# A change to a kernel

A Trainium2 kernel in raw Bass. Each change is traced through the code before it is run; then its result is given, and at the end why.

## The reference

~~~python
import numpy as np
import jax
import jax.numpy as jnp
def _softmax(x, axis=-1):
    return jax.nn.softmax(x, axis=axis)
def _gelu(x):
    return jax.nn.gelu(x, approximate=True)
def _silu(x):
    return jax.nn.silu(x)
def _sigmoid(x):
    return jax.nn.sigmoid(x)
def _layernorm(x, axis=-1, eps=1e-05):
    m = jnp.mean(x, axis=axis, keepdims=True)
    v = jnp.var(x, axis=axis, keepdims=True)
    return (x - m) / jnp.sqrt(v + eps)
def _scatter_add(tgt, idx, src, axis=0):
    return tgt.at[idx].add(src)
def _segment_sum(src, seg, n):
    return jax.ops.segment_sum(src, seg, n)
kernel_name = 'mk_cond_resid_d1_seqx_r2_4806c4'
def setup_inputs(seed: int=0):
    np.random.seed(seed)
    _w = jnp.asarray
    def _rec_inputs():
        import jax
        import jax.numpy as jnp
        _rk = jax.random.key(seed)
        x = 0.000341 + 1 * jax.random.normal(jax.random.fold_in(_rk, 1), (4, 1024, 512), jnp.float32)
        _lenS = 1024 - jax.random.randint(jax.random.fold_in(_rk, 7), (4,), 0, max(1, 1024 // 4) + 1, jnp.int32)
        _lenS2 = 1024 - jax.random.randint(jax.random.fold_in(_rk, 8), (4,), 0, max(1, 1024 // 4) + 1, jnp.int32)
        cond_512 = -0.003599 + 1.01223 * jax.random.normal(jax.random.fold_in(_rk, 11), (4, 256), jnp.float32)
        return (x, cond_512)
    x, cond_512 = _rec_inputs()
    def _L0_cond_setup():
        import jax, jax.numpy as jnp
        import numpy as np
        B, L, D = (8, 1024, 512)
        key = jax.random.key(seed)
        k0, k1, k2, k3 = jax.random.split(key, 4)
        hidden0 = jax.random.normal(k0, (B, D // 2), dtype=jnp.float32)
        hidden1 = jax.random.normal(k1, (B, D // 2), dtype=jnp.float32)
        x = jax.random.normal(k2, (B, L, D), dtype=jnp.float32)
        W = jax.random.normal(k3, (3 * D, D), dtype=jnp.float32) * (1.0 / np.sqrt(3 * D))
        b = jnp.zeros((D,), dtype=jnp.float32)
        return {'hidden0': hidden0, 'hidden1': hidden1, 'x': x, 'W': W, 'b': b}
    _L0_cond_all = _L0_cond_setup()
    _L0_cond_in = {k: v for k, v in _L0_cond_all.items() if k in ('W', 'b')}
    del _L0_cond_all
    return {'x': x, 'cond_512': cond_512, 'L0_cond_W': _L0_cond_in['W'], 'L0_cond_b': _L0_cond_in['b']}
def reference(x, cond_512, L0_cond_W, L0_cond_b):
    import jax
    import jax.numpy as jnp
    def _L0_cond_ref(hidden0, hidden1, x, W, b):
        import jax, jax.numpy as jnp
        import numpy as np
        B, L, D = (8, 1024, 512)
        hidden = jnp.concatenate([hidden0, hidden1], axis=-1)
        x_mean = jnp.mean(x, axis=1, keepdims=True)
        ones_L = jnp.ones((1, L, 1), dtype=x.dtype)
        fused = jnp.concatenate([x, x_mean * ones_L, hidden[:, None, :] * ones_L], axis=-1)
        relation = jax.nn.relu(jnp.einsum('bld,do->blo', fused, W) + b)
        return relation
    x = x + _L0_cond_ref(cond_512, cond_512, x, L0_cond_W, L0_cond_b)
    return x
_drawn_inputs = setup_inputs
def setup_inputs(seed=0):
    import zlib
    import numpy as np
    out = dict(_drawn_inputs(seed))
    spreads = {'L0_cond_b': (0.0, 0.1)}
    factors = {}
    for name, (base, spread) in spreads.items():
        noise = np.random.default_rng([zlib.crc32(name.encode()), seed]).standard_normal(out[name].shape)
        drawn = base * np.exp(spread * noise) if base else spread * noise
        out[name] = jnp.asarray(drawn.astype(out[name].dtype))
    for name, factor in factors.items():
        out[name] = (out[name] * factor).astype(out[name].dtype)
    return out
~~~

## The kernel

This version passes the check below.

~~~python
from contextlib import ExitStack
import concourse.bass as bass
from concourse import mybir
F32 = mybir.dt.float32
F32R = mybir.dt.float32r
BF16 = mybir.dt.bfloat16
ALU = mybir.AluOpType
ACT = mybir.ActivationFunctionType
P = 128
Q = 32
NQ = P // Q
ORDER = (0, 2, 1, 3)
LOW, HIGH = (0, 1), (2, 3)
NL = 512
HL = NL // 2
LB = NL // Q
XT_BANKS = 2
Y_BANKS = 4
SLOTS = 4
RELU_RING = 8
BACK_RING = 4
WARM = 10
def build(nc, x, cond, w, bvec, out):
    B, L, D = x.shape
    C = cond.shape[1]
    NK = D // P
    H = L // NL
    G = B * H
    CK = C // P
    LAST = G - 1
    assert D == NK * P and D == NQ * NK * Q and H == 2 and w.shape == (3 * D, D) and 2 * C == D
    assert B == 4 and NK % XT_BANKS == 0 and NK == Y_BANKS == BACK_RING and RELU_RING == H * NK
    PARTS = ((0, P), (P, P), (2 * P, 2 * P))
    FIRST = ((0, 0), (0, 1), (0, 2), (1, 0), (1, 1), (0, 3), (1, 2), (1, 3)) + tuple((2, k) for k in range(NK))
    pieces = [(0, *PARTS[part], k) for part, k in FIRST]
    pieces += [(g, 0, NL, k) for g in range(1, G) for k in range(NK)]
    def pieces_to(g):
        return 0 if isinstance(g, int) and g == 0 else NK * g + NK * (len(PARTS) - 1)
    tiles = [(g, t) for g in range(1, LAST) for t in range(NK)]
    SAVED = NK + 2
    X_FROM, X_BEHIND = 1, 4
    def has_x_step(n, shift=0):
        return 0 <= n - X_FROM - shift < NK * (G - SLOTS)
    BIAS_FROM, RELU_FROM, X0_FROM = 4, 9, 9
    xv = x.rearrange("b (h lb lm) (j e) -> (b h) j lm lb e", h=H, lm=Q, j=NQ)
    ov = out.rearrange("b (h lb lm) (j e) -> (b h) j lm lb e", h=H, lm=Q, j=NQ)
    NR = NL // P
    x_rows = x.rearrange("b (h r p) o -> (b h) p r o", h=H, p=P)
    out_rows = out.rearrange("b (h r p) o -> (b h) p r o", h=H, p=P)
    wv = w[0:2 * D, :].rearrange("(s j k m) o -> s j m k o", s=2, j=NQ, m=Q)
    w3v = w[2 * D:3 * D, :].rearrange("(r p k) o -> r p k o", r=2, k=CK)
    cv = cond.rearrange("b (j e) -> j b e", j=NQ)
    bias_line = nc.dram_tensor("bias_line", [2, D], F32).ap()
    DVE_T = NK // 2
    W1_COUNT = [16 * 2] + [16] * (NK - 1)
    def by_tile(rows):
        return rows.rearrange("p (j t m) -> p t j m", j=NQ, t=NK)
    def as_tiles(rows):
        return rows.rearrange("p t (j m) -> p t j m", j=NQ)
    with ExitStack() as ctx:
        def sb(name, shape, dt=F32):
            return ctx.enter_context(nc.sbuf_tensor(name, shape, dt))
        def psum(name, shape):
            return ctx.enter_context(nc.psum_tensor(name, shape, F32))
        def sem(name):
            return ctx.enter_context(nc.semaphore(name))
        xa = sb("xa", [P, G, LB, P])
        w1 = sb("w1", [P, NK, D])
        w2 = sb("w2", [P, NK, D])
        w3 = sb("w3", [P, 2, CK, D])
        w2x = sb("w2x", [P, D])
        ones = sb("ones", [P, Q])
        w1h = sb("w1h", [P, NK, NK, P], F32R)
        w1l = sb("w1l", [P, NK, NK, P], F32R)
        xh = sb("xh", [P, SLOTS, NK, NL], F32R)
        xl = sb("xl", [P, SLOTS, NK, NL], F32R)
        relu_t = sb("relu_t", [P, RELU_RING, NL])
        back = sb("back", [P, BACK_RING, LB, Q])
        cond_c = sb("cond_c", [P, Q, CK])
        cond_t = sb("cond_t", [P, CK, Q])
        b_row = sb("b_row", [P, P])
        xsum = sb("xsum", [P, G + len(PARTS) - 1, NK])
        bsum = sb("bsum", [P, NK])
        last_bias = sb("last_bias", [P, D])
        two_rows = sb("two_rows", [P, P])
        two_rows_r = sb("two_rows_r", [P, P], F32R)
        last_hl = sb("last_hl", [P, D // 2], F32R)
        const_row = sb("const_row", [P, P])
        bias_row = sb("bias_row", [P, 2, P])
        bias = sb("bias", [P, B, NK, Q])
        warm = sb("warm", [P, NL], BF16)
        act_warm = sb("act_warm", [P, 1])
        ps_xt = psum("ps_xt", [P, XT_BANKS, NL])
        ps_y = psum("ps_y", [P, Y_BANKS, NL])
        ps_const = psum("ps_const", [P, NL])
        ps_mean = psum("ps_mean", [P, NL])
        x0_landed = [sem(f"x0_landed{h}") for h in range(len(PARTS))]
        x_landed = [sem(f"x_landed{g}") for g in range(G)]
        w1_landed = [sem(f"w1_landed{k}") for k in range(NK)]
        w2_landed, w3_landed = sem("w2_landed"), sem("w3_landed")
        cond_landed, b_landed = sem("cond_landed"), sem("b_landed")
        stored = sem("stored")
        warm_zeroed, cond_zeroed, ones_set = sem("warm_zeroed"), sem("cond_zeroed"), sem("ones_set")
        w1h_ready, w1h_rest_ready, w1l_ready = sem("w1h_ready"), sem("w1h_rest_ready"), sem("w1l_ready")
        cond_spread, const_summed, const_ready = sem("cond_spread"), sem("const_summed"), sem("const_ready")
        parts_summed, bsum_ready = sem("parts_summed"), sem("bsum_ready")
        w2x_step = sem("w2x_step")
        mean_done, bias_summed, bias_ready = sem("mean_done"), sem("bias_summed"), sem("bias_ready")
        xt_ready, xh_ready, xl_ready = sem("xt_ready"), sem("xh_ready"), sem("xl_ready")
        y_ready, y_free, relu_done = sem("y_ready"), sem("y_free"), sem("relu_done")
        turned_back, added = sem("turned_back"), sem("added")
        last_x_landed = sem("last_x_landed")
        bias_stored, last_bias_landed = sem("bias_stored"), sem("last_bias_landed")
        first_x_landed, first_biased = sem("first_x_landed"), sem("first_biased")
        first_relu_done, first_added = sem("first_relu_done"), sem("first_added")
        last_biased, last_added = sem("last_biased"), sem("last_added")
        rows_zeroed, rows_set, rows_ready = sem("rows_zeroed"), sem("rows_set"), sem("rows_ready")
        last_hi_ready, last_hl_ready = sem("last_hi_ready"), sem("last_hl_ready")
        def load_x0(eng, part, quadrants):
            l, nl = PARTS[part]
            lbs = slice(l // Q, (l + nl) // Q)
            for j in quadrants:
                eng.dma_start(xa[Q * j:Q * j + Q, 0, lbs], xv[0, j, :, lbs]).then_inc(x0_landed[part], 16)
        def load_x(eng, g, quadrants):
            for j in quadrants:
                eng.dma_start(xa[Q * j:Q * j + Q, g], xv[g, j]).then_inc(x_landed[g], 16)
        def load_w1(eng, k, first, end):
            eng.dma_start(w1[Q * first:Q * end, k], wv[0, first:end, :, k]).then_inc(w1_landed[k], 16)
        def load_w2(eng, k):
            eng.dma_start(w2[:, k], wv[1, :, :, k]).then_inc(w2_landed, 16)
        first_y = w1
        first_x = xa[:, 0].rearrange("p lb e -> p (lb e)").rearrange("p (r o) -> p r o", r=NR)
        last_x = w3[:].rearrange("p r k o -> p (r k) o")
        def store_last(eng, r, cols, added_steps):
            eng.wait_ge(last_added, added_steps)
            eng.dma_start(out_rows[LAST, :, r, cols], last_x[:, r, cols]).then_inc(stored, 16)
        block = ctx.enter_context(nc.Block())
        @block.sync
        def _(sp):
            load_x0(sp, 0, LOW)
            load_w1(sp, 0, 0, NQ // 2)
            load_x0(sp, 1, LOW)
            for k in range(1, NK):
                load_w1(sp, k, 0, NQ)
            load_x0(sp, 2, ORDER)
            load_x(sp, 1, ORDER)
            sp.wait_ge(cond_zeroed, 1)
            for j in range(NQ):
                sp.dma_start(cond_c[Q * j:Q * j + B], cv[j].rearrange("b (m k) -> b m k", k=CK)).then_inc(cond_landed, 16)
            load_x(sp, 2, ORDER)
            for k in range(NK):
                load_w2(sp, k)
            for j in range(NQ):
                sp.dma_start(b_row[Q * j:Q * j + Q], bvec[P * j:P * j + P].partition_broadcast(Q)).then_inc(b_landed, 16)
            load_x(sp, 3, ORDER)
            for r in range(2):
                sp.dma_start(w3[:, r], w3v[r]).then_inc(w3_landed, 16)
            load_x(sp, 4, ORDER)
            load_x(sp, 5, ORDER)
            sp.wait_ge(bias_summed, 1)
            for j in range(NQ):
                sp.dma_start(bias_line[0, P * j:P * j + P], bias_row[Q * j, 0]).then_inc(bias_stored, 16)
            load_x(sp, 6, ORDER)
            sp.wait_ge(bias_stored, 16 * NQ)
            sp.dma_start(last_bias[:], bias_line[0].partition_broadcast(P)).then_inc(last_bias_landed, 16)
            load_x(sp, 7, ORDER)
            sp.wait_ge(xt_ready, pieces_to(1))
            for r in range(NR):
                sp.dma_start(first_x[:, r], x_rows[0, :, r]).then_inc(first_x_landed, 16)
            sp.wait_ge(const_summed, 1)
            for r in range(NR):
                sp.dma_start(last_x[:, r], x_rows[LAST, :, r]).then_inc(last_x_landed, 16)
            for g in range(1, LAST):
                if g == LAST - 2:
                    sp.wait_ge(bias_summed, B)
                    for j in range(NQ):
                        sp.dma_start(bias_line[1, P * j:P * j + P], bias_row[Q * j + B - 1, 1]).then_inc(bias_stored, 16)
                    sp.wait_ge(bias_stored, 16 * 2 * NQ)
                    sp.wait_ge(first_biased, NR)
                    sp.dma_start(last_bias[:], bias_line[1].partition_broadcast(P)).then_inc(last_bias_landed, 16)
                sp.wait_ge(added, NK * g)
                for j in ORDER:
                    sp.dma_start(ov[g, j], xa[Q * j:Q * j + Q, g]).then_inc(stored, 16)
                if g == LAST - 4:
                    for r in range(NR):
                        sp.wait_ge(first_added, r + 1)
                        sp.dma_start(out_rows[0, :, r], first_x[:, r]).then_inc(stored, 16)
            for r in range(NR - 1):
                store_last(sp, r, slice(0, D), r + 1)
            store_last(sp, NR - 1, slice(D // 2, D), NR + 1)
            sp.wait_ge(stored, 16 * (NR + NQ * (LAST - 1) + NR + 1))
        @block.gpsimd
        def _(pool):
            nc.gpsimd.memset(cond_c[:], 0.0).then_inc(cond_zeroed, 1)
            for k in range(NK):
                pool.wait_ge(w1h_ready, k + 1)
                pool.wait_ge(w1h_rest_ready, k + 1)
                nc.gpsimd.tensor_tensor(as_tiles(w1l[:, k]), by_tile(w1[:, k]), as_tiles(w1h[:, k]),
                                        ALU.subtract).then_inc(w1l_ready, 1)
            def residual(g, t, n):
                pool.wait_ge(turned_back, n)
                rows = xa[:, g, :, Q * t:Q * t + Q]
                nc.gpsimd.tensor_tensor(rows, rows, back[:, t], ALU.add).then_inc(added, 1)
            for n, (g, t) in enumerate(tiles):
                residual(g, t, n + 1)
                r = n - BIAS_FROM
                if 0 <= r < NR:
                    pool.wait_ge(y_free, r + 1)
                    pool.wait_ge(last_bias_landed, 16)
                    nc.gpsimd.tensor_tensor(first_y[:, r], first_y[:, r], last_bias[:], ALU.add).then_inc(first_biased, 1)
                r = n - X0_FROM
                if 0 <= r < NR:
                    pool.wait_ge(first_relu_done, r + 1)
                    pool.wait_ge(first_x_landed, 16 * NR)
                    nc.gpsimd.tensor_tensor(first_x[:, r], first_x[:, r], first_y[:, r], ALU.add).then_inc(first_added, 1)
        @block.scalar
        def _(act):
            load_x0(act, 0, HIGH)
            act.wait_ge(ones_set, 1)
            nc.scalar.activation(act_warm[:], ones[:, 0:1], ACT.Relu)
            load_w1(act, 0, NQ // 2, NQ)
            load_x0(act, 1, HIGH)
            def w1_high(k):
                act.wait_ge(w1_landed[k], W1_COUNT[k])
                nc.scalar.activation(as_tiles(w1h[:, k])[:, 0:DVE_T], by_tile(w1[:, k])[:, 0:DVE_T], ACT.Copy).then_inc(w1h_ready, 1)
            def x_high(n):
                g, l, nl, k = pieces[n]
                part = g + len(PARTS) - 1 if g else min(l // P, len(PARTS) - 1)
                act.wait_ge(xt_ready, n + 1)
                nc.scalar.activation(xh[:, g % SLOTS, k, l:l + nl], ps_xt[:, n % XT_BANKS, 0:nl], ACT.Copy,
                                     accum_out=xsum[:, part, k:k + 1]).then_inc(xh_ready, 1)
            def save_first(r):
                act.wait_ge(y_ready, r + 1)
                act.wait_ge(w1l_ready, r + 1)
                nc.scalar.activation(first_y[:, r].rearrange("p (j t m) -> p t j m", j=NQ, t=NK),
                                     ps_y[:, r].rearrange("p (t j m) -> p t j m", t=NK, j=NQ), ACT.Copy).then_inc(y_free, 1)
            def save(n):
                act.wait_ge(y_ready, NK + n + 1)
                nc.scalar.activation(relu_t[:, n], ps_y[:, tiles[n][1]], ACT.Copy).then_inc(y_free, 1)
            def relu(n):
                g, t = tiles[n]
                products, slot = ps_y[:, t], n % RELU_RING
                if n < SAVED:
                    act.wait_ge(y_free, NK + n + 1)
                    products = relu_t[:, slot]
                else:
                    act.wait_ge(y_ready, NK + n + 1)
                    if n >= RELU_RING:
                        act.wait_ge(turned_back, n + 1 - RELU_RING)
                if n == 0 or (g % H == 0 and t == 0):
                    act.wait_ge(bias_ready, g // H + 1)
                nc.scalar.activation(relu_t[:, slot], products, ACT.Relu,
                                     bias=bias[:, g // H, t, g // H:g // H + 1]).then_inc(relu_done if n < SAVED else y_free, 1)
            x_high(0)
            w1_high(0)
            for n in range(1, 5):
                x_high(n)
            w1_high(1)
            x_high(5)
            x_high(6)
            w1_high(2)
            x_high(7)
            w1_high(3)
            x_high(8)
            x_high(9)
            save_first(0)
            x_high(10)
            save_first(1)
            x_high(11)
            n_x = pieces_to(1)
            x_high(n_x)
            x_high(n_x + 1)
            save_first(2)
            save_first(3)
            x_high(n_x + 2)
            x_high(n_x + 3)
            n_x = pieces_to(H)
            x_high(n_x)
            x_high(n_x + 1)
            save(0)
            save(1)
            x_high(n_x + 2)
            x_high(n_x + 3)
            save(2)
            save(3)
            n_x = pieces_to(H + 1)
            x_high(n_x)
            x_high(n_x + 1)
            save(4)
            x_high(n_x + 2)
            x_high(n_x + 3)
            save(5)
            n_x = pieces_to(SLOTS)
            assert SAVED == 6
            for n in range(len(tiles)):
                relu(n)
                if has_x_step(n, X_BEHIND - X_FROM):
                    x_high(n_x)
                    n_x += 1
                r = n - RELU_FROM
                if 0 <= r < NR:
                    act.wait_ge(first_biased, r + 1)
                    nc.scalar.activation(first_y[:, r], first_y[:, r], ACT.Relu).then_inc(first_relu_done, 1)
            act.wait_ge(rows_set, 2)
            nc.scalar.activation(two_rows_r[:], two_rows[:], ACT.Copy).then_inc(rows_ready, 1)
            act.wait_ge(last_bias_landed, 16 * 2)
            nc.scalar.activation(last_hl[:], last_bias[:, D // 2:D], ACT.Copy).then_inc(last_hi_ready, 1)
            store_last(act, NR - 1, slice(0, D // 2), NR)
        @block.vector
        def _(dve):
            def turn_x(n):
                g, l, nl, k = pieces[n]
                if k == 0:
                    if g == 0:
                        dve.wait_ge(x0_landed[min(l // P, len(PARTS) - 1)], 16 * NQ)
                    else:
                        dve.wait_ge(x_landed[g], 16 * NQ)
                if n >= XT_BANKS:
                    dve.wait_ge(xl_ready, n + 1 - XT_BANKS)
                nc.vector.transpose(ps_xt[:, n % XT_BANKS, 0:nl],
                                    xa[:, g, l // Q:(l + nl) // Q, Q * k:Q * k + Q]).then_inc(xt_ready, 1)
            def x_low(n):
                g, l, nl, k = pieces[n]
                dve.wait_ge(xh_ready, n + 1)
                nc.vector.tensor_tensor(xl[:, g % SLOTS, k, l:l + nl], ps_xt[:, n % XT_BANKS, 0:nl],
                                        xh[:, g % SLOTS, k, l:l + nl], ALU.subtract).then_inc(xl_ready, 1)
            def turn_back(n):
                if n < SAVED:
                    dve.wait_ge(relu_done, n + 1)
                else:
                    dve.wait_ge(y_free, NK + n + 1)
                if n >= BACK_RING:
                    dve.wait_ge(added, n + 1 - BACK_RING)
                nc.vector.transpose(back[:, n % BACK_RING], relu_t[:, n % RELU_RING].rearrange("p (lb om) -> p lb om", om=Q)
                                    ).then_inc(turned_back, 1)
            def mean_terms(b):
                if b == 0:
                    for part in range(1, len(PARTS)):
                        if part > 1:
                            dve.wait_ge(parts_summed, part - 1)
                        nc.vector.tensor_tensor(xsum[:, part], xsum[:, part - 1], xsum[:, part], ALU.add).then_inc(parts_summed, 1)
                    dve.wait_ge(w2_landed, 16 * NK)
                    dve.wait_ge(parts_summed, len(PARTS) - 1)
                else:
                    dve.wait_ge(mean_done, b)
                    dve.wait_ge(w2x_step, NK * b)
                first = H * b + len(PARTS) - 1
                nc.vector.tensor_tensor(bsum[:], xsum[:, first], xsum[:, first + 1], ALU.add).then_inc(bsum_ready, 1)
                dve.wait_ge(bsum_ready, b + 1)
                nc.vector.tensor_scalar(w2x[:], w2[:, 0], bsum[:, 0:1], None, ALU.mult).then_inc(w2x_step, 1)
                for k in range(1, NK):
                    dve.wait_ge(w2x_step, NK * b + k)
                    nc.vector.scalar_tensor_tensor(out=w2x[:], in0=w2[:, k], scalar=bsum[:, k:k + 1], in1=w2x[:],
                                                   op0=ALU.mult, op1=ALU.add).then_inc(w2x_step, 1)
            def last_rows(step, r, y, cols):
                biased = relu_t[:, r, cols]
                dve.wait_ge(y_ready, NK * LAST + step)
                nc.vector.tensor_tensor(biased, y, last_bias[:, cols], ALU.add).then_inc(last_biased, 1)
                dve.wait_ge(last_biased, step)
                nc.vector.scalar_tensor_tensor(out=last_x[:, r, cols], in0=biased, scalar=0.0, in1=last_x[:, r, cols],
                                               op0=ALU.max, op1=ALU.add).then_inc(last_added, 1)
            def sum_bias(b):
                dve.wait_ge(mean_done, b + 1)
                row = bias_row[:, min(b, 1)]
                nc.vector.scalar_tensor_tensor(out=row, in0=ps_mean[:, 0:P], scalar=1.0 / L, in1=const_row[:],
                                               op0=ALU.mult, op1=ALU.add).then_inc(bias_summed, 1)
                dve.wait_ge(bias_summed, b + 1)
                nc.vector.transpose(bias[:, b], row.rearrange("p (t b) -> p t b", b=Q)).then_inc(bias_ready, 1)
            def turn_and_split(first, end):
                for n in range(first, end):
                    early = n + 1 < end and pieces[n + 1][3] > 0
                    if early:
                        turn_x(n + 1)
                    x_low(n)
                    if n + 1 < end and not early:
                        turn_x(n + 1)
            nc.vector.memset(warm[:], 0.0).then_inc(warm_zeroed, 1)
            nc.vector.memset(ones[:], 1.0).then_inc(ones_set, 1)
            nc.vector.memset(two_rows[:], 0.0).then_inc(rows_zeroed, 1)
            dve.wait_ge(rows_zeroed, 1)
            for p in (0, P // 2):
                nc.vector.memset(two_rows[p:p + 1], 1.0).then_inc(rows_set, 1)
            def w1_rest(k):
                dve.wait_ge(w1_landed[k], W1_COUNT[k])
                nc.vector.tensor_copy(as_tiles(w1h[:, k])[:, DVE_T:NK], by_tile(w1[:, k])[:, DVE_T:NK]).then_inc(w1h_rest_ready, 1)
            turn_x(0)
            turn_x(1)
            w1_rest(0)
            x_low(0)
            turn_x(2)
            x_low(1)
            turn_x(3)
            x_low(2)
            turn_x(4)
            x_low(3)
            w1_rest(1)
            turn_x(5)
            x_low(4)
            turn_x(6)
            x_low(5)
            turn_x(7)
            w1_rest(2)
            x_low(6)
            w1_rest(3)
            x_low(7)
            turn_x(8)
            turn_and_split(8, pieces_to(1))
            turn_x(pieces_to(1))
            turn_and_split(pieces_to(1), pieces_to(H))
            dve.wait_ge(cond_landed, 16 * NQ)
            nc.vector.transpose(cond_t[:], cond_c[:].rearrange("p m k -> p k m")).then_inc(cond_spread, 1)
            turn_x(pieces_to(H))
            turn_and_split(pieces_to(H), pieces_to(H + 1))
            mean_terms(0)
            n_x = pieces_to(H + 1)
            turn_x(n_x)
            turn_and_split(n_x, n_x + NK)
            dve.wait_ge(const_summed, 1)
            dve.wait_ge(b_landed, 16 * NQ)
            nc.vector.tensor_tensor(const_row[:], ps_const[:, 0:P], b_row[:], ALU.add).then_inc(const_ready, 1)
            dve.wait_ge(const_ready, 1)
            sum_bias(0)
            mean_terms(1)
            n_x = pieces_to(SLOTS)
            for n in range(len(tiles)):
                if n == 1:
                    sum_bias(1)
                elif n == X_FROM + 2 * NK:
                    sum_bias(2)
                elif n == X_FROM + 4 * NK + 1:
                    sum_bias(3)
                turn_back(n)
                if has_x_step(n):
                    k = (n - X_FROM) % NK
                    if k == 0:
                        turn_x(n_x)
                    if k < NK - 1:
                        turn_x(n_x + 1)
                    x_low(n_x)
                    n_x += 1
                    if pieces_to(SLOTS + H) == n_x:
                        mean_terms(2)
                    elif pieces_to(SLOTS + 2 * H) == n_x:
                        mean_terms(3)
            dve.wait_ge(last_bias_landed, 16 * 2)
            dve.wait_ge(last_x_landed, 16 * NR)
            for r in range(NR - 1):
                if r == NR - 2:
                    low = slice(P // 2, P)
                    dve.wait_ge(last_hi_ready, 1)
                    nc.vector.tensor_tensor(last_hl[low], last_bias[low, D // 2:D], last_hl[low], ALU.subtract).then_inc(last_hl_ready, 1)
                last_rows(r + 1, r, ps_y[:, r].rearrange("p (t j m) -> p j t m", t=NK, j=NQ), slice(0, D))
            last_rows(NR, NR - 1, ps_y[:, NR - 1, 0:D // 2], slice(0, D // 2))
            dve.wait_ge(y_ready, NK * LAST + NR + 1)
            rest = last_x[:, NR - 1, D // 2:D]
            nc.vector.scalar_tensor_tensor(out=rest, in0=ps_y[:, 0, 0:D // 2], scalar=0.0, in1=rest,
                                           op0=ALU.max, op1=ALU.add).then_inc(last_added, 1)
        @block.tensor
        def _(pe):
            pe.wait_ge(warm_zeroed, 1)
            for _n in range(WARM):
                nc.tensor.matmul(ps_mean[:], warm[:, 0:P], warm[:], start=True, stop=True)
            def mm(t, ls, lhs, rhs, start=False, stop=False):
                return nc.tensor.matmul(ps_y[:, t, ls], lhs, rhs, start=start, stop=stop, skip_group_check=True)
            def product(slot, k, t, ls=slice(0, NL)):
                mm(t, ls, w1h[:, k, t], xh[:, slot, k, ls], start=(k == 0))
                mm(t, ls, w1h[:, k, t], xl[:, slot, k, ls])
                return mm(t, ls, w1l[:, k, t], xh[:, slot, k, ls], stop=(k == NK - 1))
            def tile(g, slot, t):
                for k in range(NK):
                    if t == 0:
                        pe.wait_ge(xl_ready, pieces_to(g) + k + 1)
                    last = product(slot, k, t)
                last.then_inc(y_ready, 1)
            def mean_bias(b):
                pe.wait_ge(w2x_step, NK * b + NK)
                for j in range(NQ):
                    last = nc.tensor.matmul(ps_mean[Q * j:Q * j + Q, 0:P], ones[:, 0:Q], w2x[:, P * j:P * j + P], start=True, stop=True)
                last.then_inc(mean_done, 1)
            def first_rows(k, r, x, w, start=False, stop=False):
                return nc.tensor.matmul(ps_y[:, r], x[:, 0, k, P * r:P * r + P], w[:, k], start=start, stop=stop, skip_group_check=True)
            def first_low(k, stop=False):
                pe.wait_ge(w1l_ready, k + 1)
                for r in (0, 1):
                    last = first_rows(k, r, xh, w1l, stop=stop)
                    if stop:
                        last.then_inc(y_ready, 1)
            for k in range(NK):
                pe.wait_ge(w1h_ready, k + 1)
                pe.wait_ge(w1h_rest_ready, k + 1)
                for r in (0, 1):
                    piece = FIRST.index((r, k))
                    pe.wait_ge(xh_ready, piece + 1)
                    first_rows(k, r, xh, w1h, start=(k == 0))
                    pe.wait_ge(xl_ready, piece + 1)
                    first_rows(k, r, xl, w1h)
                if k == 0:
                    first_low(0)
                elif k > 1:
                    first_low(k - 1)
            first_low(NK - 1, stop=True)
            for k in range(NK):
                piece = FIRST.index((2, k))
                pe.wait_ge(xh_ready, piece + 1)
                if k == NK - 1:
                    pe.wait_ge(xl_ready, piece + 1)
                    for r in (2, 3):
                        first_rows(k, r, xh, w1h)
                        first_rows(k, r, xl, w1h)
                        first_rows(k, r, xh, w1l, stop=True).then_inc(y_ready, 1)
                    break
                for r in (2, 3):
                    first_rows(k, r, xh, w1h, start=(k == 0))
                pe.wait_ge(xl_ready, piece + 1)
                for r in (2, 3):
                    first_rows(k, r, xl, w1h)
                    first_rows(k, r, xh, w1l)
            pe.wait_ge(y_free, 2)
            for k in range(NK):
                pe.wait_ge(xl_ready, pieces_to(1) + k + 1)
                for t in (0, 1):
                    last = product(1, k, t)
                    if k == NK - 1:
                        last.then_inc(y_ready, 1)
            for t in (2, 3):
                pe.wait_ge(y_free, t + 1)
                tile(1, 1, t)
            def const_product():
                pe.wait_ge(cond_spread, 1)
                pe.wait_ge(w3_landed, 16 * 2)
                for r in range(2):
                    for k in range(CK):
                        for j in range(NQ):
                            last = nc.tensor.matmul(ps_const[Q * j:Q * j + Q, 0:P], cond_t[:, k], w3[:, r, k, P * j:P * j + P],
                                                    start=(r == 0 and k == 0), stop=(r == 1 and k == CK - 1))
                last.then_inc(const_summed, 1)
            for t in range(NK):
                pe.wait_ge(y_free, NK + t + 1)
                for k in range(NK):
                    if t == 0:
                        pe.wait_ge(xl_ready, pieces_to(H) + k + 1)
                    elif t == 2 and k == NK // 2:
                        const_product()
                        mean_bias(0)
                    last = product(H % SLOTS, k, t)
                last.then_inc(y_ready, 1)
            pe.wait_ge(bias_ready, 1)
            mean_bias(1)
            for g in range(H + 1, LAST):
                for t in range(NK):
                    pe.wait_ge(y_free, NK * (g - 1) + t + 1)
                    for k in range(NK):
                        if t == 0:
                            pe.wait_ge(xl_ready, pieces_to(g) + k + 1)
                        elif g == 2 * H and t == NK - 1 and k == NK // 2:
                            pe.wait_ge(bias_ready, 2)
                            mean_bias(2)
                        last = product(g % SLOTS, k, t)
                    last.then_inc(y_ready, 1)
                    if g == 3 * H and t == 2:
                        pe.wait_ge(bias_ready, 3)
                        mean_bias(3)
            def last_product(y, k, r, cols_h, cols_l, start, stop):
                rows = slice(P * r, P * r + P)
                slot = LAST % SLOTS
                nc.tensor.matmul(y, xh[:, slot, k, rows], cols_h, start=start, stop=False, skip_group_check=True)
                nc.tensor.matmul(y, xh[:, slot, k, rows], cols_l, start=False, stop=False, skip_group_check=True)
                return nc.tensor.matmul(y, xl[:, slot, k, rows], cols_h, start=False, stop=stop, skip_group_check=True)
            for r in range(NR - 1):
                pe.wait_ge(y_free, NK * (LAST - 1) + r + 1)
                for k in range(NK):
                    if r == 0:
                        pe.wait_ge(xl_ready, pieces_to(LAST) + k + 1)
                    last = last_product(ps_y[:, r], k, r, w1h[:, k], w1l[:, k], k == 0, k == NK - 1)
                last.then_inc(y_ready, 1)
            for half in range(2):
                if half == 0:
                    pe.wait_ge(y_free, NK * LAST)
                else:
                    pe.wait_ge(last_biased, 1)
                y = ps_y[:, (NR - 1) * (1 - half), 0:D // 2]
                if half == 1:
                    pe.wait_ge(rows_ready, 1)
                    pe.wait_ge(last_hl_ready, 1)
                    nc.tensor.matmul(y, two_rows_r[:], last_hl[:], start=True, stop=False, skip_group_check=True)
                for k in range(NK):
                    js = slice(half * NQ // 2, (half + 1) * NQ // 2)
                    cols_h = w1h[:, k].rearrange("p t (j m) -> p j t m", j=NQ)[:, js]
                    cols_l = w1l[:, k].rearrange("p t (j m) -> p j t m", j=NQ)[:, js]
                    last = last_product(y, k, NR - 1, cols_h, cols_l, k == 0 and half == 0, k == NK - 1)
                last.then_inc(y_ready, 1)
_INS = ['x', 'cond_512', 'L0_cond_W', 'L0_cond_b']
_OUTS = [((4, 1024, 512), 'float32')]
def kernel(**inputs):
    import numpy as _np
    import concourse.bacc as _bacc
    from concourse import mybir as _mybir
    from concourse.bass_utils import run_bass_kernel_spmd as _run
    nc = _bacc.Bacc("TRN2", target_bir_lowering=False, num_devices=1)
    arrays, args = {}, []
    for name in _INS:
        a = _np.ascontiguousarray(inputs[name])
        arrays[f"in_{name}_dram"] = a
        args.append(nc.dram_tensor(f"in_{name}_dram", a.shape, _mybir.dt.from_np(a.dtype), kind="ExternalInput").ap())
    for i, (shape, dtype) in enumerate(_OUTS):
        dt = _mybir.dt.from_np(_np.dtype(dtype))
        args.append(nc.dram_tensor(f"out_{i}_dram", shape, dt, kind="ExternalOutput").ap())
    build(nc, *args)
    r = _run(nc, [arrays], core_ids=[0])
    return r.results[0]["out_0_dram"]
~~~

## The check

Each version is built for the chip and then run in the instruction-level simulator with its race detector on. The run must end, and the outputs must be finite and agree with the reference within bounds. A version can fail by a data race, a semaphore race, a deadlock, NaN or inf, wrong values, a read of memory that it has not written, or a refusal by the build. The simulator fills memory that was never written with NaN and refuses most reads of bytes that still belong to an earlier tile.

## Change 1, to the kernel above

~~~diff
--- before.py
+++ after.py
@@ -38,7 +38,7 @@
         return 0 if isinstance(g, int) and g == 0 else NK * g + NK * (len(PARTS) - 1)
     tiles = [(g, t) for g in range(1, LAST) for t in range(NK)]
     SAVED = NK + 2
-    X_FROM, X_BEHIND = 1, 4
+    X_FROM, X_BEHIND = 0, 3
     def has_x_step(n, shift=0):
         return 0 <= n - X_FROM - shift < NK * (G - SLOTS)
     BIAS_FROM, RELU_FROM, X0_FROM = 4, 9, 9
@@ -68,7 +68,7 @@
         w1 = sb("w1", [P, NK, D])
         w2 = sb("w2", [P, NK, D])
         w3 = sb("w3", [P, 2, CK, D])
-        w2x = sb("w2x", [P, D])
+        w2x = sb("w2x", [P, 2, D])
         ones = sb("ones", [P, Q])
         w1h = sb("w1h", [P, NK, NK, P], F32R)
         w1l = sb("w1l", [P, NK, NK, P], F32R)
@@ -342,15 +342,17 @@
                     dve.wait_ge(w2_landed, 16 * NK)
                     dve.wait_ge(parts_summed, len(PARTS) - 1)
                 else:
-                    dve.wait_ge(mean_done, b)
                     dve.wait_ge(w2x_step, NK * b)
+                    if b > 1:
+                        dve.wait_ge(mean_done, b - 1)
+                total = w2x[:, b % 2]
                 first = H * b + len(PARTS) - 1
                 nc.vector.tensor_tensor(bsum[:], xsum[:, first], xsum[:, first + 1], ALU.add).then_inc(bsum_ready, 1)
                 dve.wait_ge(bsum_ready, b + 1)
-                nc.vector.tensor_scalar(w2x[:], w2[:, 0], bsum[:, 0:1], None, ALU.mult).then_inc(w2x_step, 1)
+                nc.vector.tensor_scalar(total, w2[:, 0], bsum[:, 0:1], None, ALU.mult).then_inc(w2x_step, 1)
                 for k in range(1, NK):
                     dve.wait_ge(w2x_step, NK * b + k)
-                    nc.vector.scalar_tensor_tensor(out=w2x[:], in0=w2[:, k], scalar=bsum[:, k:k + 1], in1=w2x[:],
+                    nc.vector.scalar_tensor_tensor(out=total, in0=w2[:, k], scalar=bsum[:, k:k + 1], in1=total,
                                                    op0=ALU.mult, op1=ALU.add).then_inc(w2x_step, 1)
             def last_rows(step, r, y, cols):
                 biased = relu_t[:, r, cols]
@@ -362,7 +364,7 @@
             def sum_bias(b):
                 dve.wait_ge(mean_done, b + 1)
                 row = bias_row[:, min(b, 1)]
-                nc.vector.scalar_tensor_tensor(out=row, in0=ps_mean[:, 0:P], scalar=1.0 / L, in1=const_row[:],
+                nc.vector.scalar_tensor_tensor(out=row, in0=ps_mean[:, P * b:P * b + P], scalar=1.0 / L, in1=const_row[:],
                                                op0=ALU.mult, op1=ALU.add).then_inc(bias_summed, 1)
                 dve.wait_ge(bias_summed, b + 1)
                 nc.vector.transpose(bias[:, b], row.rearrange("p (t b) -> p t b", b=Q)).then_inc(bias_ready, 1)
@@ -415,19 +417,18 @@
             n_x = pieces_to(H + 1)
             turn_x(n_x)
             turn_and_split(n_x, n_x + NK)
+            mean_terms(1)
             dve.wait_ge(const_summed, 1)
             dve.wait_ge(b_landed, 16 * NQ)
             nc.vector.tensor_tensor(const_row[:], ps_const[:, 0:P], b_row[:], ALU.add).then_inc(const_ready, 1)
             dve.wait_ge(const_ready, 1)
             sum_bias(0)
-            mean_terms(1)
+            sum_bias(1)
             n_x = pieces_to(SLOTS)
             for n in range(len(tiles)):
-                if n == 1:
-                    sum_bias(1)
-                elif n == X_FROM + 2 * NK:
+                if n == 2 * NK + 1:
                     sum_bias(2)
-                elif n == X_FROM + 4 * NK + 1:
+                elif n == 4 * NK + 2:
                     sum_bias(3)
                 turn_back(n)
                 if has_x_step(n):
@@ -475,7 +476,7 @@
             def mean_bias(b):
                 pe.wait_ge(w2x_step, NK * b + NK)
                 for j in range(NQ):
-                    last = nc.tensor.matmul(ps_mean[Q * j:Q * j + Q, 0:P], ones[:, 0:Q], w2x[:, P * j:P * j + P], start=True, stop=True)
+                    last = nc.tensor.matmul(ps_mean[Q * j:Q * j + Q, P * b:P * b + P], ones[:, 0:Q], w2x[:, b % 2, P * j:P * j + P], start=True, stop=True)
                 last.then_inc(mean_done, 1)
             def first_rows(k, r, x, w, start=False, stop=False):
                 return nc.tensor.matmul(ps_y[:, r], x[:, 0, k, P * r:P * r + P], w[:, k], start=start, stop=stop, skip_group_check=True)
@@ -542,23 +543,21 @@
                     elif t == 2 and k == NK // 2:
                         const_product()
                         mean_bias(0)
+                    elif t == 3 and k == NK // 2:
+                        mean_bias(1)
                     last = product(H % SLOTS, k, t)
                 last.then_inc(y_ready, 1)
-            pe.wait_ge(bias_ready, 1)
-            mean_bias(1)
             for g in range(H + 1, LAST):
                 for t in range(NK):
                     pe.wait_ge(y_free, NK * (g - 1) + t + 1)
                     for k in range(NK):
                         if t == 0:
                             pe.wait_ge(xl_ready, pieces_to(g) + k + 1)
-                        elif g == 2 * H and t == NK - 1 and k == NK // 2:
-                            pe.wait_ge(bias_ready, 2)
-                            mean_bias(2)
                         last = product(g % SLOTS, k, t)
                     last.then_inc(y_ready, 1)
-                    if g == 3 * H and t == 2:
-                        pe.wait_ge(bias_ready, 3)
+                    if g == 2 * H and t == 2:
+                        mean_bias(2)
+                    elif g == 3 * H and t == 1:
                         mean_bias(3)
             def last_product(y, k, r, cols_h, cols_l, start, stop):
                 rows = slice(P * r, P * r + P)
~~~

### Trace

1. Hunks in order.
- `X_FROM, X_BEHIND = 0, 3`: x steps move one trip earlier on DVE; the ACT shift stays 3.
- `w2x` becomes `[P, 2, D]`: 2 KiB more per partition.
- `mean_terms`: `mean_done >= b` becomes `mean_done >= b - 1` for b > 1; it writes `w2x[:, b % 2]`.
- `sum_bias` reads `ps_mean[:, P*b:P*b+P]`.
- DVE: `mean_terms(1)` moves ahead of `const_row` and `sum_bias(0)`; `sum_bias(1)` follows `sum_bias(0)`; `sum_bias(2)` at n = 9, `sum_bias(3)` at n = 18.
- `mean_bias` writes `ps_mean[quadrant j, P*b:P*b+P]` and reads `w2x[:, b % 2]`.
- PE: `mean_bias(1)` moves into group 2, t = 3, k = 2; `mean_bias(2)` after g = 4, t = 2; `mean_bias(3)` after g = 6, t = 1; the waits `bias_ready >= 1, 2, 3` are removed.

2. Numbers. NK = 4, G = 8, LAST = 7, 24 tiles, `pieces_to(g) = 4g + 8` for g > 0. `ps_mean` is `[128, 512]` fp32, 2 KiB per partition, one bank. The four slices `P*b:P*b+P` are columns 0-127, 128-255, 256-383, 384-511 of that one bank, in bounds. Both `mean_bias` and `sum_bias` cover all four quadrants.

3. SBUF growth is 2 KiB. The large tensors in KiB per partition: xa 64, w1, w2, w3 8 each, w1h, w1l 8 each, xh, xl 32 each, relu_t 16, back 8, sum 192. The small ones in bytes: w2x 4096, last_bias 2048, bias 2048, last_hl 1024, bias_row 1024, warm 1024, b_row, two_rows, two_rows_r, const_row 512 each, cond_c, cond_t 256 each, ones 128, xsum 160, bsum 16, act_warm 4: 14132. Total 196608 + 14132 = 210740 bytes against about 208 KiB = 212992. It fits with about 2.2 KiB to spare.

4. `w2x` slots. `mean_terms(b)` writes slot b % 2, which `mean_bias(b - 2)` read. For b = 2 the wait is `mean_done >= 1`, raised by the last matmul of `mean_bias(0)`; for b = 3, `mean_done >= 2`. `mean_terms(1)` writes slot 1, unread before. PE reads only after `w2x_step >= NK*b + NK`. `bsum` is rewritten after `w2x_step >= NK*b`, when its last reader is done. `mean_terms(1)` needs `xsum[:, 4]` and `xsum[:, 5]`, written by `x_high` of pieces 16-23; `x_low(23)` waited `xh_ready >= 24` before it. Closed.

5. Does a deadlock arise in the prologue? PE `mean_bias(0)` needs `w2x_step >= 4`; `mean_bias(1)` needs 8. DVE reaches `mean_terms(1)` after `turn_and_split(20, 24)`, which needs ACT's `x_high(23)`, behind `save(4)`, which needs `y_ready >= 9`, group 2 tile 0. That precedes both. `mean_terms(1)` waits on nothing from PE. DVE then waits `const_summed >= 1`, `mean_done >= 1`, `mean_done >= 2`, all raised by PE without further DVE work. ACT `save(5)` needs `y_ready >= 10`, tile 1. PE's t = 3 needs `y_free >= 8`, from `save(3)`. No cycle.

6. Are `mean_bias(1)` on PE and `sum_bias(0)` on DVE ordered? `sum_bias(0)` waits `mean_done >= 1` and reads `ps_mean[:, 0:128]`. `mean_bias(1)` waits only `w2x_step >= 8` and writes `ps_mean[:, 128:256]`. The eighth `w2x_step` comes from `mean_terms(1)`, which now stands before `sum_bias(0)` in the DVE stream, so it says nothing of that read. The other PE wait, `y_free >= 8`, comes from `save(3)`, long before. The removed `pe.wait_ge(bias_ready, 1)` was the line that put the write after the read. In the other direction the read waits for `mean_done >= 1`, not 2. So the two accesses are unordered: different columns, same bank, same quadrants. The Trainium skill, "PSUM — Partial Sum Buffer", states that two engines on one bank and quadrant collide even at disjoint columns, and that guards go by bank and quadrant, not by address. The timing is close too: both are released just after `mean_terms(1)` ends, the DVE read after one `const_row` add. This is a PSUM bank conflict.

7. Written-bits. Every mean matmul has `start=True, stop=True`; the clear over the bank touches bits, not data, so batch 0's columns survive `mean_bias(1)`. Values would be right without the collision.

8. `mean_bias(2)` and `(3)` against earlier reads. `mean_terms(2)` runs when `n_x` reaches 32: start 24, one step per n from 0, so at n = 7. It follows `sum_bias(1)` in DVE order, and `dve.wait_ge(bias_summed, 2)` completes that read first; `w2x_step >= 12` carries it to PE. `mean_terms(3)` at `n_x = 40`, n = 15, follows `sum_bias(2)` at n = 9 likewise. These two are ordered. `sum_bias(1)` waits `mean_done >= 2`, with no PE writer in flight.

9. Does `X_FROM = 0` overwrite `xh`/`xl` slots early? ACT's `x_high` steps run at n = 3..18 as before: piece 24 + (n - 3). Piece 24 (group 4, slot 0) follows `relu(3)`; group 0's products ended at `y_ready >= 4`. Piece 28 (group 5, slot 1) at n = 7; group 1 ended at `y_ready` 8. Piece 32 (group 6, slot 2) at n = 11 after `relu(11)`, `y_ready >= 16`; piece 36 (slot 3) at n = 15, `y_ready >= 20`. `x_low` waits `xh_ready`, so `xl` inherits this.

10. Deadlock in the loop? DVE at trip n: `turn_back(n)`, then `x_low(24 + n)`, needing ACT through `relu(n + 3)`. `relu(m)` needs `turned_back >= m - 7` and `y_ready >= m + 5`. At n = 5, `relu(8)` needs `y_ready >= 13`, group 3 tile 0, with `xl_ready >= 24`; its `bias_ready >= 2` at `relu(4)` is already met. At n = 7, `relu(10)`, `y_ready >= 15`, group 3. At n = 8, `x_low(32)` needs `relu(11)`, fine. At n = 9, `sum_bias(2)` needs `mean_done >= 3`, after g = 4, t = 2, which waits `y_free >= 15`, that is `relu(10)`, and `w2x_step >= 12` from n = 7. Met; then `x_low(33)` needs `relu(12)` with `bias_ready >= 3`, just given. At n = 15, `x_low(39)` needs `relu(18)`, `y_ready >= 23`, g = 5, t = 2, ahead of `mean_bias(3)`. At n = 18, `sum_bias(3)` needs g = 6, t = 1, `y_free >= 22`, `relu(17)`. Met. `turn_x` on `ps_xt` keeps its `xl_ready` wait. No cycle appears.

11. `bias_row[:, 1]` is rewritten by `sum_bias(2)`, `(3)` after the earlier transpose. `sum_bias(2)` waits `mean_done >= 3`, downstream of `relu(10)`, after `bias_ready >= 2`. `sum_bias(3)` is downstream of `relu(17)`, after `bias_ready >= 3`. Ordered.

12. Weighing. Space, slots, values and liveness close. The one fault is step 6: the write of `mean_bias(1)` and the read of `sum_bias(0)` share the bank of `ps_mean` with no semaphore between them on any schedule. Only a detector that compares bytes alone would miss it. The forecast is a data race, a PSUM bank conflict.

Verdict before the run: it fails with a data race (chance of passing: 22 in 100).

### Result

The version failed with a data race.

~~~text
PsumBankConflict: PSUM bank conflict (core 0): DVE READ(ps_mean) and the earlier PE WRITE(ps_mean) both use PSUM bank 7, partitions 0-31, and nothing orders them: the earlier instruction is PE instruction #169 and engine DVE is only synchronized with PE instructions through #156.
Prior Instruction I-1037 :  PE Matmult wait:S[w2x_step]>=8 out=[dt.float32@ps_mean_set+128:[[512, 32], [1, 128]]] in=[dt.float32@w2x_set+512:[[1024, 128], [1, 128]], dt.float32@ones_set:[[32, 128], [1, 32]]] start_tensor_calc=True stop_tensor_calc=True tile_size=(128, 32) tile_position=(0, 0) 
Current Instruction I-616 : DVE TensorScalarPtr wait:S[mean_done]>=1 out=[dt.float32@bias_row_set:[[256, 128], [1, 128]]] in=[dt.float32@ps_mean_set:[[512, 128], [1, 128]], 0.0009765625, dt.float32@const_row_set:[[128, 128], [1, 128]]] op0=AluOpType.mult reverse0=False op1=AluOpType.add reverse1=False apply_transpose=False is_tensor_scalar_addr=False is_scalar_tensor_tensor=True is_tensor_tensor_scan=False negate_second_output=False  update:S[bias_summed]++1
~~~

## Trying a fix

Step 6 found this fault: PE #169, the `ps_mean` write of `mean_bias(1)` behind `w2x_step >= 8`, against the DVE read of `sum_bias(0)`, whose `mean_done >= 1` covers PE only through #156. The read can be made to wait for both writes; `mean_done >= 2` suffices.

~~~diff
--- before.py
+++ after.py
@@ -363,5 +363,5 @@
                                                op0=ALU.max, op1=ALU.add).then_inc(last_added, 1)
             def sum_bias(b):
-                dve.wait_ge(mean_done, b + 1)
+                dve.wait_ge(mean_done, max(b + 1, 2))
                 row = bias_row[:, min(b, 1)]
                 nc.vector.scalar_tensor_tensor(out=row, in0=ps_mean[:, P * b:P * b + P], scalar=1.0 / L, in1=const_row[:],
~~~

`sum_bias(0)` now reads after both PE writes, and `mean_bias(2)` follows both early reads through `bias_summed` and `w2x_step >= 12`. The new risk is a deadlock, but the second `mean_done` needs only `save(3)` and `mean_terms(1)`, which precede the wait. `sum_bias(1)` already needed that count. No space is added. What remains is a fault in the shifted loop that the first error hid; the recounted waits of trips 7, 9, 15 and 18 close. Chance of passing: 92 in 100.

The patched version passed the check.

The run confirms that the race is gone and nothing it hid shows; no chip ran it. The patch cures the fault and keeps every line of the change. It gives up the freedom of `sum_bias(0)` to run while PE is still between `mean_bias(0)`, in tile t = 2, and `mean_bias(1)`, in tile t = 3. No other place needs mending. The forecast's "needs only" leaves out `cond_spread` and `w3_landed`, though DVE's wait for `const_summed >= 1` already covers both.

## Why change 1 failed

By the Trainium skill, "PSUM — Partial Sum Buffer", two engines must not use one bank and quadrant at once, even at disjoint columns. In the passing kernel two waits protected the read: `bias_ready >= 1`, and `w2x_step >= 8`, since `mean_terms(1)` stood after `sum_bias(0)`. A chip could be harmed too: an overlap in time raises `PSUM_COLLISION` and mostly gives the reader wrong data (not run).

The trace in hindsight. The forecast was right, and step 6 decided it. Step 6 credits the removed `bias_ready` wait alone, though in the passing kernel `w2x_step >= 8` also followed the read, so the move of `mean_terms(1)` was needed for the fault as well. Step 9 is false in "as before": `has_x_step` subtracts `X_FROM` as well as the shift, so the x steps on ACT ran at n = 4..19 before the change and run at n = 3..18 after it; the slot checks of step 9 use the new trips and hold. The result settles the doubt of step 12: the detector checks bank and quadrant, not only bytes. It also confirms step 3, since the build found space under a limit that the step took as approximate. The failing run stopped at the conflict, so it did not test what follows. The patched version keeps the slices, the slots, the new order and the removed waits, and its pass bears out the conclusions of steps 4, 5, 7, 8, 10 and 11, with `sum_bias(0)` held to the later count.

To carry over. When a change drops a wait because producer and consumer now use different column slices of a PSUM tensor, compute which bank and quadrants the slices fall in. If they share both, a semaphore, directly or through a chain of waits, must still order the accesses of the two engines, or the slices must be moved so that they differ in bank or in quadrant.
